# A change to a kernel

A Trainium2 kernel in Tile. Each change is traced through the code before it is run; then its result is given, and at the end why.

## The inputs

From the reference program:

~~~python
kernel_name = 'mk_conv_attn_hybrid_d4_conv_nhwc96_6cbbf9'
~~~

The reference program's inputs, by name, type and shape:

~~~text
x: float32 [4, 64, 64, 96]
L0_conv_W_in: float32 [384, 96]
L0_conv_conv_w: float32 [192, 192, 3, 3]
L0_conv_conv_b: float32 [192]
L0_conv_x_proj_w: float32 [38, 192]
L0_conv_dt_proj_w: float32 [192, 6]
L0_conv_dt_proj_b: float32 [192]
L0_conv_A_logs: float32 [192, 16]
L0_conv_Ds: float32 [192]
L0_conv_W_out: float32 [96, 192]
L1_conv_dw_kernel: float32 [3, 3, 1, 96]
L1_conv_dw_bias: float32 [96]
L1_conv_pw_kernel: float32 [1, 1, 96, 96]
L1_conv_pw_bias: float32 [96]
L1_conv_gamma: float32 [96]
L1_conv_beta: float32 [96]
L1_conv_moving_mean: float32 [96]
L1_conv_moving_var: float32 [96]
L2_attn_Wqkv: float32 [96, 288]
L2_attn_bqkv: float32 [288]
L2_attn_Wff: float32 [96, 96]
L2_attn_bff: float32 [96]
L2_ffn_W1: float32 [384, 96]
L2_ffn_b1: float32 [384]
L2_ffn_W2: float32 [96, 384]
L2_ffn_b2: float32 [96]
L3_attn_w1: float32 [192, 96]
L3_attn_bn1_gamma: float32 [192]
L3_attn_bn1_beta: float32 [192]
L3_attn_bn1_mean: float32 [192]
L3_attn_bn1_var: float32 [192]
L3_attn_r: float32 [192, 192]
L3_attn_i: float32 [192, 192]
L3_attn_rb: float32 [192]
L3_attn_ib: float32 [192]
L3_attn_w2: float32 [96, 192]
L3_attn_bn2_gamma: float32 [96]
L3_attn_bn2_beta: float32 [96]
L3_attn_bn2_mean: float32 [96]
L3_attn_bn2_var: float32 [96]
L3_ffn_W1: float32 [384, 96]
L3_ffn_b1: float32 [384]
L3_ffn_W2: float32 [96, 384]
L3_ffn_b2: float32 [96]
~~~

## The kernel

This version passes the check below. Parts that the changes do not touch are left out, as marked.

~~~python
from contextlib import ExitStack
from itertools import chain
import numpy as np
import concourse.bass as bass
import concourse.tile as tile
from concourse import mybir
from concourse._compat import with_exitstack
F32 = mybir.dt.float32
F16 = mybir.dt.float16
F8 = mybir.dt.float8e5
AF = mybir.ActivationFunctionType
ALU = mybir.AluOpType
PSUM = bass.MemoryType.PSUM
DRAM = bass.MemoryType.DRAM
NB = 4
HW = 64
L = HW * HW
C = 96
DI = 192
NS = 16
NG = DI // 8
RK = 6
BLK = 512
NBLK = L // BLK
# ... lines 25 to 29 left out
def tap_window(ky, kx, r0):
    dy, dx = ky - 1, kx - 1
    ra, rb = max(0, -dy - r0), min(RPB, HW - dy - r0)
    ca, cb = max(0, -dx), min(HW, HW - dx)
    return dy, dx, ra, rb, ca, cb
CH = 1024
NCH = L // CH
NEXT = "next"
LONG = "long"
class Region:
    def __init__(self, tc):
        self.tc, self.stack = tc, ExitStack()
    def sbuf(self, name):
        return self.stack.enter_context(self.tc.tile_pool(name=name, bufs=1, reuse_waits="tile"))
    def psum(self, name):
        return self.stack.enter_context(
            self.tc.tile_pool(name=name, bufs=1, space=PSUM, reuse_waits="tile")
        )
    def close(self):
        self.stack.close()
@with_exitstack
def layers(ctx: ExitStack, tc: tile.TileContext, a: dict, out):
    nc = tc.nc
    ca = ctx.enter_context(tc.tile_pool(name="a_const", bufs=1))
    cb = ctx.enter_context(tc.tile_pool(name="b_const", bufs=1))
    dr = ctx.enter_context(tc.tile_pool(name="dram", bufs=1, space=DRAM))
    ordered = [False]
    def const(name, shape, src, pool=None):
# ... lines 58 to 69 stand in the diff
    d4 = const("d4", [C, 2], a["ds"])
    nega = const("nega", [128, NG], a["a_logs"])
    nc.vector.tensor_scalar(d4, d4, 4.0, None, ALU.mult)
    nc.scalar.activation(nega, nega, AF.Exp)
    nc.vector.tensor_scalar(nega, nega, -1.0, None, ALU.mult)
    num = ca.tile([128, 4], F32, tag="num", name="num")
    for k, v in enumerate((1.0, -1.0, 1e-5, 1.5)):
        nc.vector.memset(num[:, k : k + 1], v)
    def dram(name, shape):
        return [dr.tile(shape, F32, tag=f"{name}{b}", name=f"{name}{b}") for b in range(NB)]
    delta_s = [dram("delta_s", [DI, L]), dram("deltaT_s", [DI, L])]
    du_s = [dram("du_s", [DI, L]), dram("duT_s", [DI, L])]
    bc_s = [dram("bc_s", [2 * NS, L]), dram("bcT_s", [2 * NS, L])]
    y_s = [dram("y_s", [DI, L]), dram("yT_s", [DI, L])]
    y2_s = dram("y2_s", [DI, L])
    ud_s = dram("ud_s", [DI, L])
    sz_s = dram("sz_s", [DI, L])
    x1 = dram("x1", [C, L])
    z_s = dram("z_s", [128, 3, N1 * N1])
    def natural_exp():
        ins = nc.scalar.preload_act_table_set("natural_log_exp_and_others")
        if not ordered[0]:
            tc.keep_in_program_order(ins)
    late = []
    def store(dst, src):
        late.append((dst, src))
    def flush():
        for dst, src in late:
# ... lines 98 to 149 stand in the diff
    us, xps, xbs, szs = {}, {}, {}, {}
    def bank_taker(pool, n):
        free = list(range(n))
        def take(name, rows=C, cols=BLK, held=()):
            while not free:
                yield NEXT
                if held:
                    yield from settle(held)
            k = free.pop(0)
            t = pool.tile([128, BLK], F32, tag=f"bank{k}", name=name)
            return t[:rows, :cols], lambda: free.append(k)
        return take
    def settle(held):
        while held:
            cost, f, args = held.pop()
            yield cost
            f(*args)
# ... lines 167 to 218 stand in the diff
                nc.sync.dma_start(
                    xb[:, : hi - lo, :],
                    x[:, lo * HW : hi * HW].rearrange("p (r w) -> p r w", w=HW),
                )
                return xb
            nxt = load_x(0)
            for i in range(NBLK):
                yield from until(lambda: i - 2 < count("conv") and i - 2 < count("z"))
# ... lines 227 to 230 left out
                xb = xbs[b, i] = nxt
                nc.scalar.activation(
                    xb[:, :n, :], xb[:, :n, :], AF.Identity, scale=gn[:, 0:1], bias=gn[:, 1:2]
                )
                xp = xps[b, i] = wk.tile([C, 2, RPB + 2, HW], F32, tag="xp", name="xp", bufs=2)
                for c in range(2):
                    for ra, rb in ((0, 5), (5, n)):
                        p, give = yield from take("p_xp", C, (rb - ra) * HW)
                        yield (0.8, 0, 0, 0)
                        nc.tensor.matmul(
                            p, lhsT=w_in[:, c * C : (c + 1) * C], rhs=xb[:, ra:rb, :],
# ... lines 242 to 245 left out
                        nc.scalar.copy(xp[:, c, ra:rb, :], p.rearrange("p (r w) -> p r w", w=HW))
                        give()
                done["project", b] = i + 1
                if i + 1 < NBLK:
                    yield from until(lambda: i - 1 < count("z"))
                    yield (0, 0, 0, 0, 1)
# ... lines 252 to 262 stand in the diff
                    nc.tensor.matmul(
                        p, lhsT=w_in[:, DI + c * C : DI + (c + 1) * C],
                        rhs=xb[:, r0 - lo : r0 - lo + RPB, :], start=True, stop=True,
# ... lines 266 to 268 left out
                    nc.scalar.copy(sz[:, c, :], p)
                    give()
                done["z", b] = i + 1
        def convolve():
            for i in range(NBLK):
                yield from until(lambda: i < count("project"))
                r0, lo, hi = rows_of(i)
                xp = xps.pop((b, i))
                for oc in range(2):
                    p, give = yield from take("p_conv")
                    pr = p.rearrange("p (r w) -> p r w", w=HW)
                    todo = [(t, kc) for t in conv_taps() for kc in range(2)]
                    for k, ((ky, kx), kc) in enumerate(todo):
# ... lines 282 to 284 left out
                        at = r0 + dy - lo
                        nc.tensor.matmul(
                            pr[:, ra:rb, ca_:cb_],
                            lhsT=conv_w[:, kc, ky * 3 + kx, oc * C : (oc + 1) * C],
                            rhs=xp[:, kc, at + ra : at + rb, ca_ + dx : cb_ + dx],
# ... lines 290 to 297 stand in the diff
                    yield (0, 0.68, 0, 0)
                    nc.scalar.activation(
                        u[:, oc, :], p, AF.Identity, bias=conv_b[:, oc : oc + 1]
                    )
                    give()
                done["u", b] = i + 1
        def k2(name, rows=C):
            return wk.tile([rows, BLK], F32, tag=name, name=name, bufs=2 * deep)
        soft = []
        def gates():
            for i in range(NBLK):
                yield from until(lambda: i < count("u") and i < count("z"))
                cols = slice(i * BLK, (i + 1) * BLK)
                u = us[b, i]
                sz = szs.pop((b, i))
                yield LONG
                flush()
# ... lines 315 to 322 left out
                for c in range(2):
                    ud = k2("ud")
# ... lines 325 to 357 left out
        def scan_inputs():
            for k in range(2 * NBLK):
# ... lines 360 to 362 left out
                e, r, w, lg, u = soft.pop(0)
                yield (0, 0, 1.25, 0)
                flush()
                done["back", b] = k // 2
                nc.gpsimd.tensor_tensor(w, w, e, ALU.subtract)
                yield (0, 0, 1.25, 0)
                nc.gpsimd.tensor_tensor(r, r, lg, ALU.add)
                yield (0, 0, 1.25, 0)
                nc.gpsimd.tensor_tensor(r, r, w, ALU.subtract)
                store(delta_s[0][b][rows, cols], r)
                yield (0, 0, 1.25, 0, 1.6)
                flush()
                nc.gpsimd.tensor_tensor(u, r, u, ALU.mult)
                store(du_s[0][b][rows, cols], u)
                done["soft" + str(c), b] = i + 1
            yield NEXT
            flush()
# ... lines 380 to 394 stand in the diff
            nxt.append(load_terms(k))
        yield NEXT
        yield NEXT
        sums = {}
        used = set()
        def gate(k, p, give, sz):
            nc.vector.tensor_tensor(sz, p, sz, ALU.mult)
            give()
            sums[k] = sz
        def add_up():
            held = []
# ... lines 406 to 412 stand in the diff
                for j, x in enumerate(nxt.pop(0)):
                    nc.tensor.matmul(p, lhsT=ident[:C, :C], rhs=x, start=(j == 0), stop=(j == 2))
                yield from settle(held)
                held.append(((0, 0, 0, 0.7), gate, (k, p, give, sz)))
                yield NEXT
                if k + 1 + ahead < 2 * NBLK:
                    yield (0, 0, 0, 0, 2.4)
                    nxt.append(load_terms(k + 1 + ahead))
            yield from settle(held)
        yield ("beside", add_up())
# ... lines 423 to 430 stand in the diff
                if c == 0:
                    p, give = yield from take("p_out")
                yield (0.9, 0, 0, 0)
                y = sums.pop(2 * i + c)
                nc.tensor.matmul(p, lhsT=w_out[:, c, :], rhs=y, start=(c == 0), stop=(c == 1))
                used.add(2 * i + c)
            yield NEXT
            yield (0, 0, 0, 0.7)
            nc.vector.tensor_tensor(xr, p, xr, ALU.add)
            give()
            yield NEXT
# ... lines 442 to 454 stand in the diff
    setup = ExitStack()
    tmp = setup.enter_context(tc.tile_pool(name="b_setup", bufs=4))
    tps = setup.enter_context(tc.tile_pool(name="b_setup_psum", bufs=1, space=PSUM))
    def scratch(name, shape):
        return tmp.tile(shape, F32, tag="w_tmp", name=name)
    def rsqrt(t, eps):
        nc.vector.tensor_scalar(t, t, eps, None, ALU.add)
        nc.scalar.activation(t, t, AF.Sqrt)
        nc.vector.reciprocal(t, t)
    pw = const("pw", [C, C], a["pw"], cb)
    dw = const("dw", [C, 9], a["dw"], cb)
    l1v = const("l1v", [C, 6], a["l1v"], cb)
    taps = cb.tile([C, 9, C], F32, tag="taps", name="taps")
    for t in range(9):
        nc.vector.tensor_scalar(taps[:, t, :], pw, dw[:, t : t + 1], None, ALU.mult)
    l1s = cb.tile([C, 2], F32, tag="l1s", name="l1s")
# ... lines 471 to 495 left out
        for k, shape in (("b1", [128, 3]), ("b2", [C, 1])):
# ... lines 497 to 511 left out
    nc.vector.tensor_tensor(bn1["mean"], bn1["mean"], bn1["gamma"], ALU.mult)
# ... lines 513 to 539 left out
    def evacuate(dst, src, relu=False):
# ... lines 541 to 543 left out
        elif relu:
            nc.vector.tensor_scalar(dst, src, 0.0, None, ALU.max)
        else:
            nc.vector.tensor_copy(dst, src)
    def add_to(dst, src):
        (nc.gpsimd if ordered[0] else nc.vector).tensor_tensor(dst, dst, src, ALU.add)
    def rest(b, take, deep):
        outer = Region(tc)
        t = outer.sbuf(f"t{b}").tile([C, L], F32, tag="t", name="t")
        ready = {}
        def count(stage):
            return ready.get(stage, 0)
        def layer1(wk):
            x3 = x1[b].rearrange("p (r w) -> p r w", w=HW)
            def load(i):
                r0, lo, hi = rows_of(i)
# ... lines 560 to 565 stand in the diff
            def finish(i, p, give):
                nc.scalar.activation(
                    t[:, blk(i)], p, AF.Identity, scale=l1s[:, 0:1], bias=l1s[:, 1:2]
                )
                give()
# ... lines 571 to 583 stand in the diff
                    nc.tensor.matmul(
                        p3[:, ra:rb, ca_:cb_], lhsT=taps[:, ky * 3 + kx, :],
                        rhs=x[:, at + ra : at + rb, ca_ + dx : cb_ + dx],
# ... lines 587 to 590 left out
                held.append(((0, 0.68, 0, 0), finish, (i, p, give)))
            yield NEXT
            yield from settle(held)
        def layernorm(wk, hold, dst, source, result, previous=None):
            def half_of(h):
                half = range(h * NBLK // 2, (h + 1) * NBLK // 2)
                yield from until(lambda: count(source) > half[0])
                yield from until(lambda: h == 0 or (result, "var", 0) in ready)
                pv, give_v = yield from take("p_var", 128)
                held, squares = [], []
                def variance():
                    i, sq = squares.pop(0)
                    at = 32 * (i - half[0])
# ... lines 604 to 612 left out
                for i in half:
                    yield from until(lambda: count(source) > i)
                    pm, give = yield from take("p_mean", C, held=held)
# ... lines 616 to 638 left out
                nc.vector.scalar_tensor_tensor(w, pv, 1e-5, w, ALU.add, ALU.mult)
                give_v()
                ready[result, "var", h] = True
# ... lines 642 to 644 left out
                (nc.gpsimd if ordered[0] else nc.vector).tensor_tensor(y, y, w, ALU.mult)
                yield NEXT
                yield NEXT
                def scale(i, pr, give):
                    kept = {} if dst.dtype == F32 else {"saturate": False}
                    nc.vector.tensor_tensor(dst[:, blk(i)], hold[:, blk(i)], pr, ALU.mult, **kept)
                    give()
                    ready[result] = i + 1
                held = []
# ... lines 654 to 660 stand in the diff
                yield from settle(held)
            return [half_of(0), half_of(1)]
        def attention(wk, ln):
            yield from until(lambda: count("ln_a") > 0)
            pg, give_g = yield from take("p_gram", C + 1, C + 1)
            before = None
            def gram(i, lt):
                for j in range(4):
                    nc.tensor.matmul(
                        pg, lhsT=lt[:, j, :], rhs=lt[:, j, :],
                        start=(i == 0 and j == 0), stop=(i == NBLK - 1 and j == 3),
                    )
            for i in range(NBLK):
                yield from until(lambda: count("ln_a") > i)
# ... lines 675 to 677 left out
                for j in range(4):
                    at = i * BLK + j * 128
# ... lines 680 to 691 left out
                return wk.tile([rows, cols], F32, tag="at", name=name, bufs=5)
            step = (0.5, 0.3, 0, 0)
# ... lines 694 to 724 left out
            def add(i, p, give):
# ... lines 726 to 739 left out
        def feed_forward(wk, weights, q, source, result, write=None):
# ... lines 741 to 743 left out
            def first():
                for i in range(NBLK):
# ... lines 746 to 765 left out
                    h = wk.tile([128, 3, BLK], F8, tag="h8", name="h8", bufs=2)
                    engine.tensor_copy(h, y, saturate=False)
                    hs[i] = h
            def second():
                for i in range(NBLK):
                    yield from until(lambda: i in hs)
# ... lines 772 to 774 left out
                    h = hs.pop(i)
                    for j in range(3):
                        nc.tensor.matmul(
                            p, lhsT=w2[:, j, :], rhs=h[:, j, :], start=(j == 0), stop=(j == 2)
                        )
# ... lines 780 to 786 stand in the diff
                    engine.tensor_tensor(t[:, blk(i)], t[:, blk(i)], z, ALU.add)
                    if write is not None:
                        write(i)
                    ready[result] = i + 1
                yield NEXT
                flush()
            return [second(), first()]
        def filter_in(wk, ln):
            ln3 = ln.rearrange("p (n1 n2) -> p n1 n2", n2=N1)
            def third(hc):
                hs = slice(hc * N1, (hc + 1) * N1)
                yield from until(lambda: count("hb") >= hc)
                hb = wk.tile([128, N1, N1], F32, tag="hb", name="hb")
                z = wk.tile([128, N1, N1], F32, tag="z", name="z")
                def gate(k, p, give):
# ... lines 802 to 849 left out
        def filter_mid(wk, os_):
            def load(k0):
                z = wk.tile([128, 3, 4, N1], F32, tag="zl", name="zl", bufs=3)
                nc.sync.dma_start(
                    z.rearrange("p h k c -> p h (k c)"), z_s[b][:, :, k0 * N1 : (k0 + 4) * N1]
                )
                tw = wk.tile([128, 4, 128], F32, tag="tw", name="tw", bufs=3)
                nc.sync.dma_start(tw, a["dft2"][:, k0 : k0 + 4, :])
                return z, tw
            nxt = [load(0), load(4)]
# ... lines 860 to 870 left out
            for k0 in range(0, N1 + 4, 4):
                if k0 < N1:
# ... lines 873 to 887 left out
                    for j in range(4):
                        at = N1 * (j % 2)
# ... lines 890 to 935 left out
        def filter_out(wk, vs):
            t3 = t.rearrange("p (n1 n2) -> p n2 n1", n2=N1)
            def load(n0):
                tw = wk.tile([128, 4, N1], F32, tag="itw", name="itw", bufs=3 * deep)
                nc.sync.dma_start(tw, a["idft2"][:, n0 : n0 + 4, :])
                return tw
            nxt = [load(0), load(4), load(8)]
            yield NEXT
            yield NEXT
            def add(n0, p, give):
# ... lines 946 to 971 left out
        wk = mid.sbuf(f"mid{b}")
# ... lines 973 to 981 left out
        inner = Region(tc)
        yield [filter_in(inner.sbuf(f"filter_in{b}"), ln)], [inner, normal]
        wide, inner = Region(tc), Region(tc)
        os_ = wide.sbuf(f"os{b}").tile([128, N1, C], F32, tag="os", name="os")
        yield [filter_mid(inner.sbuf(f"filter_mid{b}"), os_), shift()], [inner]
        vs = wide.sbuf(f"vs{b}").tile([128, N1, C], F32, tag="vs", name="vs")
        yield [filter_turn(os_, vs)], []
        inner = Region(tc)
        yield [filter_out(inner.sbuf(f"filter_out{b}"), vs)], [inner, wide]
        def write(i):
            store(out[:, b * L + i * BLK : b * L + (i + 1) * BLK], t[:, blk(i)])
        last = Region(tc)
        wk = last.sbuf(f"last{b}")
        hold = wk.tile([C, L], F32, tag="hold", name="hold")
        q8 = wk.tile([C, L], F8, tag="q8", name="q8")
        ready["t4"] = NBLK
        yield [
# ... lines 999 to 1037 stand in the diff
        return slice(q * CH, (q + 1) * CH)
    halves = [(b, o) for b in range(NB) for o in ((0, 1) if b < NB - 1 else (1, 0))]
    phases = [(b, g, o) for b, o in halves for g in range(NG)]
    N = len(phases)
    dls, Bs, Ss, reps, pys, yss = {}, {}, {}, {}, {}, {}
    def load_delta(n, q):
        if n < N:
            b, g, o = phases[n]
            t = dls[n, q] = big.tile([128, CH], F32, tag="dl", name="dl", bufs=5)
            nc.sync.dma_start(
                t, delta_s[o][b][g * 8 : g * 8 + 8, chunk(q)].unsqueeze(0).broadcast_to([NS, 8, CH])
            )
    def load_du(n, q):
        if n < N:
            b, g, o = phases[n]
            t = Bs[n, q] = big.tile([128, CH], F32, tag="B", name="B", bufs=8)
# ... lines 1054 to 1072 left out
            pa = ps.tile([128, CH], F32, tag="pa", name="pa", bufs=2)
# ... lines 1074 to 1076 left out
    def reduce(n, half):
        if n < 0:
            return
        py = pys[n, half] = ps.tile([128, BLK], F32, tag="py", name="py")
        for j in range(4):
            q, k = 2 * half + j // 2, j % 2
            nc.tensor.matmul(
                py[32 * j : 32 * j + 32, :], lhsT=red, rhs=Ss[n, q][:, k * BLK : (k + 1) * BLK],
                start=True, stop=True,
            )
    def result(n, half):
        if n >= 0:
            ys = yss[n, half] = big.tile([128, BLK], F32, tag="ys", name="ys", bufs=2)
            nc.scalar.copy(ys, pys.pop((n, half)))
    def store_result(n, half):
        if n < 0:
            return
        b, g, o = phases[n]
        ys = yss.pop((n, half))
        for j in range(4):
            i = 4 * half + j
# ... lines 1098 to 1183 stand in the diff
        load_delta(0, q)
        times_b(0, q)
    for q in range(NCH):
        load_rep(0, 1, q)
        load_du(1, q)
    with tc.manual_schedule():
        ordered[0] = True
        pa = decay(0, 0)
        for n in range(N + 1):
            h = n // NG
            end = n == N
            for q in range(NCH):
# ... lines 1196 to 1198 left out
                    load_delta(n + 1, 0)
                if n % NG == 0 and 0 < n < N and q > 0:
                    load_rep(h, 1, q - 1)
# ... lines 1202 to 1212 stand in the diff
                if end:
                    continue
                s = Ss[n, q] = big.tile([128, CH], F32, tag="S", name="S", bufs=5)
                nc.vector.tensor_tensor_scan(
                    s, pa, Bs[n, q], Ss[n, q - 1][:, CH - 1 : CH] if q else 0.0, ALU.mult, ALU.add
                )
                if q < 3:
# ... lines 1220 to 1235 stand in the diff
                if k > 0:
                    load_du(n + 2, k - 1)
                if n % NG == NG - 2:
# ... lines 1239 to 1245 left out
                nc.vector.tensor_tensor_scan(
                    pa[:, ::-1], pa[:, ::-1], Bs[n, q][:, ::-1],
                    edge if k else 0.0, ALU.mult, ALU.add,
                )
                if k < 3:
                    edge = big.tile([128, 1], F32, tag="edge", name="edge", bufs=2)
                    nc.vector.tensor_copy(edge, pa[:, 0:1])
                nc.vector.tensor_tensor(Ss[n, q], Ss[n, q], pa, ALU.add)
                if k > 0:
                    times_c(n, q + 1)
                if k == 3:
# ... lines 1257 to 1272 stand in the diff
    f = lambda v: np.ascontiguousarray(v)
    cols = lambda v, n: f(v.reshape(n, -1).T)
    o = {}
    o["xT"] = f(i["x"].reshape(NB * L, C).T)
    o["w_inT"] = f(i["L0_conv_W_in"].T)
    w = i["L0_conv_conv_w"].reshape(DI, 2, C, 9)
    o["convT"] = f(w.transpose(2, 1, 3, 0))
    o["conv_b"] = cols(i["L0_conv_conv_b"], 2)
    o["xprojT"] = f(i["L0_conv_x_proj_w"].reshape(RK + 2 * NS, 2, C).transpose(2, 1, 0))
    o["dt_wT"] = f(i["L0_conv_dt_proj_w"].T)
    o["dt_b"] = cols(i["L0_conv_dt_proj_b"], 2)
    o["a_logs"] = f(i["L0_conv_A_logs"].reshape(NG, 8, NS).transpose(2, 1, 0).reshape(128, NG))
    o["ds"] = cols(i["L0_conv_Ds"], 2)
    o["w_outT"] = f(i["L0_conv_W_out"].reshape(C, 2, C).transpose(2, 1, 0))
    ch = np.arange(C) // 3
    o["gavg"] = (ch[:, None] == ch[None, :]).astype(np.float32) / np.float32(3)
    o["red"] = (np.arange(128)[:, None] % 8 == np.arange(32)[None, :]).astype(np.float32)
# ... lines 1290 to 1300 stand in the diff
    o["dw"] = f(i["L1_conv_dw_kernel"].reshape(9, C).T)
    o["l1v"] = f(
        np.stack(
# ... lines 1304 to 1308 left out
    o["wk_a"] = f(np.concatenate([w[:, C : 2 * C], v[None, C : 2 * C]]))
    o["wv_a"] = f(np.concatenate([w[:, 2 * C :], v[None, 2 * C :]]))
# ... lines 1311 to 1329 left out
    turn = lambda k: np.exp(2j * np.pi * (k % L) / L)
    def pairs(m, axis):
# ... lines 1332 to 1344 left out
def kernel(**inputs):
# ... lines 1346 to 1349 left out
    for name, v in host_layout({k: np.asarray(v) for k, v in inputs.items()}).items():
        arrays[f"in_{name}"] = v
        args[name] = nc.dram_tensor(
# ... lines 1353 to 1359 left out
~~~

## The check

Each version is built for the chip and then run in the instruction-level simulator with its race detector on. The run must end, and the outputs must be finite and agree with the reference within bounds. A version can fail by a data race, a semaphore race, a deadlock, NaN or inf, wrong values, a read of memory that it has not written, or a refusal by the build. The simulator fills memory that was never written with NaN and refuses most reads of bytes that still belong to an earlier tile. Tile gives a tile its slot at its first write; tiles of one tag take their slots in the order in which the code first writes them, while other ready work may be reordered; a deadlock over slots is found when the kernel is built.

## Change 1, to the kernel above

~~~diff
--- before.py
+++ after.py
@@ -58,12 +58,7 @@
         t = (pool or ca).tile(shape, F32, tag=name, name=name)
         nc.sync.dma_start(t, src)
         return t
-    gavg = const("gavg", [C, C], a["gavg"])
-    w_in = const("w_in", [C, 2 * DI], a["w_inT"])
-    conv_w = const("conv_w", [C, 2, 9, DI], a["convT"])
     conv_b = const("conv_b", [C, 2], a["conv_b"])
-    xproj = const("xproj", [C, 2, RK + 2 * NS], a["xprojT"])
-    dt_w = const("dt_w", [RK, DI], a["dt_wT"])
     dt_b = const("dt_b", [C, 2], a["dt_b"])
     w_out = const("w_out", [C, 2, C], a["w_outT"])
     red = const("red", [128, 32], a["red"])
@@ -98,52 +93,38 @@
             nc.sync.dma_start(dst, src)
         late.clear()
     done = {}
-    def turn(pool, pairs, roomy):
-        width = CH if roomy else CH // 4
+    def turn(side, pairs):
+        width = L // 16
         w = width // HW
-        def load(k):
-            src = pairs[k][0]
-            t = pool.tile([C, L], F32, tag="turn", name="turn", bufs=2 if roomy else 1)
-            nc.sync.dma_start(t[: src.shape[0], :], src)
-            return t
-        def copy(o, t, q):
-            nc.scalar.copy(
-                o.rearrange("p (w h) -> p w h", h=HW),
-                t.rearrange("p (h w) -> p w h", w=HW)[:, q * w : (q + 1) * w, :],
-            )
-        nxt = None
-        for k, (src, dst) in enumerate(pairs):
-            if nxt is None:
-                yield (0, 0, 0, 0, 6.3)
-                nxt = load(k)
-                for _ in range(5):
-                    yield NEXT
-            t, nxt = nxt, None
-            if roomy and k + 1 < len(pairs):
-                yield (0, 0, 0, 0, 6.3)
-                nxt = load(k + 1)
+        t = side[:, :L]
+        for src, dst in pairs:
             n = src.shape[0]
+            yield (0, 0, 0, 0, 6.3)
+            nc.sync.dma_start(t[:n, :], src)
+            for _ in range(5):
+                yield NEXT
             for q in range(L // width):
                 yield (0, 1.94 * width / CH, 0, 0, 6.3 * width / L)
+                o = side[:n, L + (q % 2) * width : L + (q % 2 + 1) * width]
+                nc.scalar.copy(
+                    o.rearrange("p (w h) -> p w h", h=HW),
+                    t[:n, :].rearrange("p (h w) -> p w h", w=HW)[:, q * w : (q + 1) * w, :],
+                )
+                store(dst[:, q * width : (q + 1) * width], o)
+                yield NEXT
                 flush()
-                o = pool.tile([C, width], F32, tag="turned", name="turned", bufs=3 if roomy else 2)
-                copy(o[:n, :], t[:n, :], q)
-                store(dst[:, q * width : (q + 1) * width], o[:n, :])
-                if not roomy:
-                    yield NEXT
-                    flush()
-                    yield NEXT
-        yield NEXT
-        flush()
     def halves_of(src, dst):
         return [(src[k * C : (k + 1) * C, :], dst[k * C : (k + 1) * C, :]) for k in range(2)]
-    def turns(pool, b, roomy):
+    def turns(side, b):
+        yield from until(lambda: done.get(("back", b), 0) == NBLK)
         pairs = [(bc_s[0][b], bc_s[1][b])]
         for s in (delta_s, du_s):
             pairs += halves_of(s[0][b], s[1][b])
-        yield from turn(pool, pairs, roomy)
-    def turn_back(pool, b, roomy):
-        yield from turn(pool, halves_of(y_s[1][b], y2_s[b]), roomy)
+        yield from turn(side, pairs)
+        done["turns", b] = True
+    def turn_back(side, b):
+        yield from until(lambda: ("columns", b) in done)
+        yield from turn(side, halves_of(y_s[1][b], y2_s[b]))
     def rows_of(i):
         r0 = RPB * i
         return r0, max(r0 - 1, 0), min(r0 + RPB + 1, HW)
@@ -167,52 +148,60 @@
     def until(ready):
         while not ready():
             yield NEXT
-    def before_scans(b, wk, take, deep=1, more=0, prev=None):
+    kept = []
+    norm = {}
+    def group_norm(wk, take, images, ready):
+        n = len(images)
+        mv = ca.tile([C, n, 2], F32, tag=f"mv{n}", name="mv")
+        held = []
+        yield from until(ready)
+        for k, b in enumerate(images):
+            stats = wk.tile([C, NBLK, 6], F32, tag="stats", name="stats", bufs=2)
+            for i in range(NBLK):
+                xs = wk.tile([C, BLK], F32, tag="xs", name="xs", bufs=4)
+                nc.sync.dma_start(xs, a["xT"][:, b * L + i * BLK : b * L + (i + 1) * BLK])
+                nc.vector.bn_stats(stats[:, i, :], xs)
+                if i % 2 == 1 and n > 1:
+                    yield NEXT
+            nc.vector.bn_aggr(mv[:, k, :], stats.rearrange("p a b -> p (a b)"))
+        gn, d = (ca.tile([C, k, n], F32, tag=f"gn{k}{n}", name="gn") for k in (2, 3))
+        mean, var, t = (d[:, k, :] for k in range(3))
+        gavg = kept[0]
+        pm, give = yield from take("pm", C, n)
+        nc.tensor.matmul(pm, lhsT=gavg, rhs=mv[:, :, 0], start=True, stop=True)
+        nc.vector.tensor_copy(mean, pm)
+        give()
+        nc.vector.tensor_tensor(t, mv[:, :, 0], mean, ALU.subtract)
+        nc.vector.tensor_tensor(t, t, t, ALU.mult)
+        nc.vector.tensor_tensor(t, t, mv[:, :, 1], ALU.add)
+        pv, give = yield from take("pv", C, n)
+        nc.tensor.matmul(pv, lhsT=gavg, rhs=t, start=True, stop=True)
+        nc.vector.tensor_scalar(var, pv, 1e-5, None, ALU.add)
+        give()
+        nc.scalar.activation(var, var, AF.Sqrt)
+        natural_exp()
+        nc.vector.reciprocal(gn[:, 0, :], var)
+        nc.vector.tensor_tensor(gn[:, 1, :], mean, gn[:, 0, :], ALU.mult)
+        nc.vector.tensor_scalar(gn[:, 1, :], gn[:, 1, :], -1.0, None, ALU.mult)
+        for k, b in enumerate(images):
+            norm[b] = gn[:, :, k]
+    def before_scans(b, wk, take, deep=1, prev=None):
         x = a["xT"][:, b * L : (b + 1) * L]
-        xs_tag = "xs" if more else "ud"
+        if prev is None:
+            kept[:] = [
+                const("gavg", [C, C], a["gavg"], wk),
+                const("w_in", [C, 2 * DI], a["w_inT"], wk),
+                const("conv_w", [C, 2, 9, DI], a["convT"], wk),
+                const("xproj", [C, 2, RK + 2 * NS], a["xprojT"], wk),
+                const("dt_w", [RK, DI], a["dt_wT"], wk),
+            ]
+        gavg, w_in, conv_w, xproj, dt_w = kept
         def count(stage):
             before = NBLK if prev is None else done[stage, prev]
             return done.get((stage, b), 0) + before - NBLK
         def project():
-            stats = wk.tile([C, NBLK, 6], F32, tag="stats", name="stats")
-            held = []
-            for i in range(NBLK + 2):
-                if i >= 2:
-                    yield (0, 0, 0, 0.7)
-                    nc.vector.bn_stats(stats[:, i - 2, :], held[i - 2])
-                else:
-                    yield NEXT
-                if i < NBLK:
-                    yield (0, 0, 0, 0, 0.8)
-                    held.append(wk.tile([C, BLK], F32, tag=xs_tag, name="xs", bufs=2 * deep))
-                    nc.sync.dma_start(held[i], x[:, i * BLK : (i + 1) * BLK])
-            mv = wk.tile([C, 2], F32, tag="mv", name="mv")
-            nc.vector.bn_aggr(mv, stats.rearrange("p a b -> p (a b)"))
-            gn = wk.tile([C, 4], F32, tag="gn", name="gn", bufs=2)
-            pm, give = yield from take("pm", C, 1)
-            nc.tensor.matmul(pm, lhsT=gavg, rhs=mv[:, 0:1], start=True, stop=True)
-            yield NEXT
-            yield (0.5, 0.3, 1, 0)
-            nc.scalar.copy(gn[:, 2:3], pm)
-            give()
-            nc.gpsimd.tensor_tensor(gn[:, 3:4], mv[:, 0:1], gn[:, 2:3], ALU.subtract)
-            nc.gpsimd.tensor_tensor(gn[:, 3:4], gn[:, 3:4], gn[:, 3:4], ALU.mult)
-            nc.gpsimd.tensor_tensor(gn[:, 3:4], gn[:, 3:4], mv[:, 1:2], ALU.add)
-            pv, give = yield from take("pv", C, 1)
-            nc.tensor.matmul(pv, lhsT=gavg, rhs=gn[:, 3:4], start=True, stop=True)
-            yield NEXT
-            yield (0, 0, 0, 0.2)
-            nc.vector.tensor_scalar(gn[:, 3:4], pv, 1e-5, None, ALU.add)
-            give()
-            yield NEXT
-            yield LONG
-            nc.scalar.activation(gn[:, 3:4], gn[:, 3:4], AF.Sqrt)
-            natural_exp()
-            yield NEXT
-            yield (0, 0, 1, 0.2)
-            nc.vector.reciprocal(gn[:, 0:1], gn[:, 3:4])
-            nc.gpsimd.tensor_tensor(gn[:, 1:2], gn[:, 2:3], gn[:, 0:1], ALU.mult)
-            nc.gpsimd.tensor_scalar(gn[:, 1:2], gn[:, 1:2], -1.0, None, ALU.mult)
+            yield from until(lambda: b in norm and count("z") > -2)
+            gn = norm[b]
             def load_x(i):
                 _, lo, hi = rows_of(i)
                 xb = wk.tile([C, RPB + 2, HW], F32, tag="xb", name="xb", bufs=2)
@@ -252,11 +241,11 @@
                     nxt = load_x(i + 1)
         def project_z():
             for i in range(NBLK):
-                yield from until(lambda: (b, i) in xbs and i - deep - more < count("gate"))
+                yield from until(lambda: (b, i) in xbs and i - deep < count("gate"))
                 yield NEXT
                 r0, lo, hi = rows_of(i)
                 xb = xbs.pop((b, i))
-                sz = szs[b, i] = wk.tile([C, 2, BLK], F32, tag="sz", name="sz", bufs=deep + more)
+                sz = szs[b, i] = wk.tile([C, 2, BLK], F32, tag="sz", name="sz", bufs=deep)
                 for c in range(2):
                     p, give = yield from take("p_z")
                     yield (1, 0, 0, 0)
@@ -290,8 +279,8 @@
                             start=(k == 0), stop=(k == len(todo) - 1),
                         )
                     if oc == 0:
-                        yield from until(lambda: i - 2 - more < count("back"))
-                        u = us[b, i] = wk.tile([C, 2, BLK], F32, tag="u", name="u", bufs=2 + more)
+                        yield from until(lambda: i - 2 < count("back"))
+                        u = us[b, i] = wk.tile([C, 2, BLK], F32, tag="u", name="u", bufs=2)
                     else:
                         done["conv", b] = i + 1
                     yield NEXT
@@ -380,15 +369,16 @@
             done["back", b] = NBLK
             yield NEXT
         return [scan_inputs(), gates(), convolve(), project_z(), project()]
-    def post(wk, take, b, ahead):
-        def load(name, src, k, bufs):
+    def post(place, take, b, ahead):
+        yield from until(lambda: ("scans", b) in done)
+        def load(name, src, k):
             i, c = divmod(k, 2)
-            t = wk.tile([C, BLK], F32, tag=name, name=name, bufs=bufs)
+            t = place(name, k)
             nc.sync.dma_start(t, src[b][c * C : (c + 1) * C, i * BLK : (i + 1) * BLK])
             return t
         def load_terms(k):
             terms = (("y_in", y_s[0]), ("u_in", ud_s), ("y2_in", y2_s))
-            return [load(name, src, k, 1 + ahead) for name, src in terms]
+            return [load(name, src, k) for name, src in terms]
         nxt = []
         for k in range(1 + ahead):
             yield (0, 0, 0, 0, 2.4)
@@ -406,7 +396,7 @@
             for k in range(2 * NBLK):
                 yield from until(lambda: k < 2 or k - 2 in used)
                 yield (0, 0, 0, 0, 0.8)
-                sz = load("sz_in", sz_s, k, 2)
+                sz = load("sz_in", sz_s, k)
                 p, give = yield from take("p_y", C, held=held)
                 yield (2.4, 0, 0, 0)
                 flush()
@@ -423,8 +413,7 @@
         for i in range(NBLK):
             cols = slice(i * BLK, (i + 1) * BLK)
             p = None
-            flush()
-            xr = wk.tile([C, BLK], F32, tag="xr", name="xr", bufs=ahead)
+            xr = place("xr", i)
             nc.sync.dma_start(xr, a["xT"][:, b * L + i * BLK : b * L + (i + 1) * BLK])
             for c in range(2):
                 yield from until(lambda: 2 * i + c in sums)
@@ -442,13 +431,13 @@
             yield (0, 0.63, 0, 0, 1.6)
             nc.scalar.activation(xr, xr, AF.Relu)
             store(x1[b][:, cols], xr)
-        yield NEXT
-        flush()
-        yield NEXT
+            yield NEXT
+            flush()
+            done["x1", b] = i + 1
     ident = const("ident", [128, 128], a["ident"], cb)
     mean_w = const("mean_w", [C, 32], a["mean_w"], cb)
     centre = const("centre", [C, C], a["centre"], cb)
-    pick = const("pick", [128, 4, C], a["pick"], cb)
+    pick = const("pick", [128, C], a["pick"], cb)
     head_mask = const("head_mask", [C, C], a["head_mask"], cb)
     dft1 = const("dft1", [128, 2, N1], a["dft1"], cb)
     idft1 = const("idft1", [128, 2, N1], a["idft1"], cb)
@@ -560,6 +549,9 @@
                 x = wk.tile([C, RPB + 2, HW], F32, tag="x", name="x", bufs=2)
                 nc.sync.dma_start(x[:, : hi - lo, :], x3[:, lo:hi, :])
                 return x
+            def arrived(i):
+                return done.get(("x1", b), 0) >= min(i + 2, NBLK)
+            yield from until(lambda: arrived(0))
             nxt = load(0)
             yield NEXT
             held = []
@@ -571,13 +563,17 @@
                 ready["t1"] = i + 1
             for i in range(NBLK):
                 r0, lo, hi = rows_of(i)
-                x = nxt
+                if nxt is None:
+                    yield from until(lambda: arrived(i))
+                    nxt = load(i)
+                    yield NEXT
+                x, nxt = nxt, None
                 p, give = yield from take("p_l1", C, held=held)
                 p3 = p.rearrange("p (r w) -> p r w", w=HW)
                 for k, (ky, kx) in enumerate(conv_taps()):
                     if k % 3 == 0:
                         yield (2.4, 0, 0, 0, 0 if k else 1)
-                        if k == 0 and i + 1 < NBLK:
+                        if nxt is None and i + 1 < NBLK and arrived(i + 1):
                             nxt = load(i + 1)
                     dy, dx, ra, rb, ca_, cb_ = tap_window(ky, kx, r0)
                     at = r0 + dy - lo
@@ -654,7 +650,8 @@
                 for i in half:
                     pr, give = yield from take("p_rstd", C, held=held)
                     yield (1, 0, 0, 0)
-                    nc.tensor.matmul(pr, lhsT=pick[:, i - half[0], :], rhs=y, start=True, stop=True)
+                    at = slice(32 * (i - half[0]), 32 * (i - half[0]) + 32)
+                    nc.tensor.matmul(pr, lhsT=pick[at, :], rhs=y[at, :], start=True, stop=True)
                     yield from settle(held)
                     held.append(((0, 0, 0, 0.7), scale, (i, pr, give)))
                 yield NEXT
@@ -780,7 +777,7 @@
                     yield NEXT
                     yield (0, 1.1, 1.3, 0, 0.8 if write else 0)
                     flush()
-                    z = wk.tile([C, BLK], F16, tag="z16", name="z16", bufs=2)
+                    z = wk.tile([C, BLK], F16, tag="z16", name="z16")
                     nc.scalar.copy(z, p)
                     give()
                     nc.scalar.activation(z, z, AF.Identity, bias=b2)
@@ -999,39 +996,30 @@
             *feed_forward(wk, ffn3, q8, "q8_3", "t5", write),
             *layernorm(wk, hold, q8, "t4", "q8_3"),
         ], [last, outer]
-    def within(name, make):
+    def main_lane(take):
         region = Region(tc)
-        yield from make(region.sbuf(name))
-        yield NEXT
-        region.close()
-    def surroundings(b, take):
-        ahead = {0: (1, 2), 1: (3,)}.get(b, ())
-        def after():
-            yield from within(f"back{b}", lambda wk: turn_back(wk, b - 1, not ahead))
-            yield from within(f"post{b}", lambda wk: post(wk, take, b - 1, 1 if ahead else 2))
-        if b == 0:
-            yield [within("turn0", lambda wk: turns(wk, 0, True))], []
-            region = Region(tc)
-            wk = region.sbuf("pre12")
-            yield [
-                chain(*pair)
-                for pair in zip(*(before_scans(k, wk, take, 1, 1, j and ahead[0] or None) for j, k in enumerate(ahead)))
-            ], [region]
-        else:
-            region = Region(tc)
-            wk = region.sbuf(f"pre{ahead[0]}") if ahead else None
-            streams = [g for k in ahead for g in before_scans(k, wk, take)]
-            yield [after(), *streams], [region]
-        for k in ahead:
-            yield [within(f"turn{k}", lambda wk: turns(wk, k, True))], []
-        if b > 0:
-            yield from rest(b - 1, take, 1)
-    def last_back():
-        yield [within("back_last", lambda wk: turn_back(wk, NB - 1, True))], []
+        wk = region.sbuf("pre")
+        images = [before_scans(b, wk, take, prev=b - 1 if b > 1 else None) for b in range(1, NB)]
+        yield [chain(*parts) for parts in zip(*images)], [region]
+        for b in range(NB - 1):
+            yield from rest(b, take, 1)
+    def side_lane(take, side):
+        def place(name, k):
+            at = 8 if name == "xr" else 2 * ("y_in", "u_in", "y2_in", "sz_in").index(name) + k % 2
+            return side[:, at * BLK : (at + 1) * BLK]
+        steps = [turns(side, 0), turns(side, 1), turn_back(side, 0), post(place, take, 0, 1)]
+        steps += [turns(side, 2), turns(side, 3), turn_back(side, 1), post(place, take, 1, 1)]
+        steps += [turn_back(side, 2), post(place, take, 2, 1), turn_back(side, 3)]
+        for s in steps:
+            yield [s], []
     def tail():
         region = Region(tc)
         take = bank_taker(region.psum("tail_psum"), 8)
-        yield [within("tail_post", lambda wk: post(wk, take, NB - 1, 2))], []
+        inner = Region(tc)
+        wk = inner.sbuf("tail_post")
+        def place(name, k):
+            return wk.tile([C, BLK], F32, tag=name, name=name, bufs=3)
+        yield [post(place, take, NB - 1, 2)], [inner]
         yield from rest(NB - 1, take, 2)
         region.close()
     def chunk(q):
@@ -1098,86 +1086,99 @@
             nc.sync.dma_start(
                 y_s[o][b][g * 8 : g * 8 + 8, i * BLK : (i + 1) * BLK], ys[32 * j : 32 * j + 8, :]
             )
-    stages = []
-    streams = []
-    closing = []
+    lanes = []
+    class Lane:
+        def __init__(self, stages):
+            self.stages, self.streams, self.closing = stages, [], []
+        def live(self):
+            while not self.streams:
+                for r in self.closing:
+                    r.close()
+                self.closing = []
+                got = next(self.stages, None)
+                if got is None:
+                    return False
+                for g in got[0]:
+                    self.launch(g)
+                self.closing = got[1]
+            return True
+        def launch(self, gen):
+            s = [gen, None]
+            self.advance(s)
+            if s[1] is not None:
+                self.streams.append(s)
+        def advance(self, s):
+            s[1] = next(s[0], None)
+            while isinstance(s[1], tuple) and s[1][0] == "beside":
+                self.launch(s[1][1])
+                s[1] = next(s[0], None)
     credit = [0.0] * 5
     gains = [
-        (3, 1.6, 0.2, 0.4, 1), (3, 1.2, 0.8, 0.4, 1), (1, 1.8, 0.8, 0.4, 1), (3, 1.8, 0.8, 0.4, 1),
-        (3, 2.6, 2.2, 0.4, 1), (3, 2.0, 0.8, 0.4, 1), (3, 2.0, 0.8, 0.4, 1), (1, 2.0, 0.8, 0.4, 1),
+        (3, 1.6, 0.2, 0.8, 1.2), (3, 1.2, 0.8, 0.8, 1.2),
+        (1, 1.8, 0.8, 0.8, 1.2), (3, 1.8, 0.8, 0.8, 1.2),
+        (3, 2.6, 2.2, 0.8, 1.2), (3, 2.0, 0.8, 0.8, 1.2),
+        (3, 2.0, 0.8, 0.8, 1.2), (1, 2.0, 0.8, 0.8, 1.2),
     ]
     cap = (4.0, 3.4, 2.6, 1.4, 4.0)
-    def advance(s):
-        s[1] = next(s[0], None)
-        while isinstance(s[1], tuple) and s[1][0] == "beside":
-            launch(s[1][1])
-            s[1] = next(s[0], None)
-    def launch(gen):
-        s = [gen, None]
-        advance(s)
-        if s[1] is not None:
-            streams.append(s)
-    def begin(gens, regions):
-        for g in gens:
-            launch(g)
-        closing.extend(regions)
-    def stage():
-        while not streams:
-            for r in closing:
-                r.close()
-            closing.clear()
-            if not stages:
-                return False
-            got = next(stages[0], None)
-            if got is None:
-                stages.pop(0)
-            else:
-                begin(*got)
-        return True
     def pieces(step):
         for e in range(5):
             credit[e] = min(cap[e], credit[e] + gains[step][e])
-        if not stage():
-            return
-        for s in list(streams):
-            while s[1] is not None:
-                if s[1] == NEXT:
-                    advance(s)
-                    break
-                if s[1] == LONG:
-                    if step != 4:
+        for lane in list(lanes):
+            if not lane.live():
+                lanes.remove(lane)
+                continue
+            for s in list(lane.streams):
+                while s[1] is not None:
+                    if s[1] == NEXT:
+                        lane.advance(s)
                         break
-                    cost = (0, 5.0, 0, 0)
-                else:
-                    cost = s[1]
-                    if any(c > 0 and credit[e] < min(c, cap[e]) - 0.5 for e, c in enumerate(cost)):
-                        break
-                for e in range(len(cost)):
-                    credit[e] -= cost[e]
-                advance(s)
-            if s[1] is None:
-                streams.remove(s)
-    def drain():
+                    if s[1] == LONG:
+                        if step != 4:
+                            break
+                        cost = (0, 5.0, 0, 0)
+                    else:
+                        cost = s[1]
+                        if any(
+                            c > 0 and credit[e] < min(c, cap[e]) - 0.5 for e, c in enumerate(cost)
+                        ):
+                            break
+                    for e in range(len(cost)):
+                        credit[e] -= cost[e]
+                    lane.advance(s)
+                if s[1] is None:
+                    lane.streams.remove(s)
+    def drain(lanes):
         idle = 0
-        while stage():
+        lanes = list(lanes)
+        while lanes:
             idle += 1
-            assert idle < 3000, [(g[0].__name__, g[1], g[0].gi_frame.f_locals) for g in streams]
-            for s in list(streams):
-                while s[1] is not None:
-                    last = s[1]
-                    advance(s)
-                    if last == NEXT:
-                        break
-                if s[1] is None:
-                    streams.remove(s)
+            assert idle < 9000, [(g[0].__name__, g[1]) for x in lanes for g in x.streams]
+            for lane in list(lanes):
+                if not lane.live():
+                    lanes.remove(lane)
+                    continue
+                for s in list(lane.streams):
+                    while s[1] is not None:
+                        last = s[1]
+                        lane.advance(s)
+                        if last == NEXT:
+                            break
+                    if s[1] is None:
+                        lane.streams.remove(s)
     head = Region(tc)
-    begin(before_scans(0, head.sbuf("pre0"), bank_taker(head.psum("head_psum"), 8), 2), [head])
-    drain()
+    wk = head.sbuf("pre0")
+    take = bank_taker(head.psum("head_psum"), 8)
+    streams = before_scans(0, wk, take, 2)
+    streams.insert(0, group_norm(wk, take, (0,), lambda: True))
+    streams.append(group_norm(wk, take, (1, 2, 3), lambda: done.get(("conv", 0), 0) > 1))
+    drain([Lane(iter([(streams, [head])]))])
     core = ExitStack()
     big = core.enter_context(tc.tile_pool(name="scan", bufs=1))
     ps = core.enter_context(tc.tile_pool(name="scan_psum", bufs=1, space=PSUM))
     beside = Region(tc)
     take = bank_taker(beside.psum("beside_psum"), 3)
+    side = big.tile([C, 9 * BLK], F32, tag="side", name="side")
+    lanes += [Lane(side_lane(take, side)), Lane(main_lane(take))]
     for q in range(NCH):
         load_rep(0, 0, q)
         load_du(0, q)
@@ -1202,11 +1203,10 @@
                 later = decay(n, q + 1) if q < 3 else decay(n, 2)
                 if q == 0:
                     times_c(n - 1, 0)
+                if q == 1:
                     result(n - 1, 1)
-                if q == 1:
+                if q == 2:
                     store_result(n - 1, 1)
-                if q == 3:
-                    result(n - 1, 0)
                 times_b(n + 1, q)
                 if q == 2:
                     reduce(n - 1, 0)
@@ -1220,16 +1220,21 @@
                     pa = later
                 pieces(q)
             if end:
+                result(n - 1, 0)
                 store_result(n - 1, 0)
                 break
             if n % NG == 0 and n > 0:
                 load_rep(h, 1, 3)
-            if n % (2 * NG) == 1:
-                stages.append(surroundings(phases[n][0], take))
-            if n == N - NG + 1:
-                stages.append(last_back())
+            if n % NG == 1 and n > 1:
+                b, o = halves[h - 1]
+                if o == 1:
+                    done["columns", b] = True
+                if o == 1 and b < NB - 1:
+                    done["scans", b] = True
             for k, q in enumerate(reversed(range(NCH))):
                 if k == 0:
+                    result(n - 1, 0)
+                if k == 1:
                     store_result(n - 1, 0)
                 if k < 3:
                     load_delta(n + 1, 1 + k)
@@ -1257,16 +1262,15 @@
                     reduce(n, 1)
                 pieces(4 + k)
             pa = later
-            if n % (2 * NG) == 2 * NG - 4:
-                b = phases[n][0] + 1
-                if b < NB:
-                    assert done.get(("back", b), 0) == NBLK, (n, done)
-        drain()
+            if n % NG == NG - 4 and h + 1 < len(halves):
+                b, o = halves[h + 1]
+                assert done.get(("turns", b)) if o else done.get(("back", b)) == NBLK, (n, done)
+        done["scans", NB - 1] = True
+        drain(lanes)
     ordered[0] = False
     beside.close()
     core.close()
-    stages.append(tail())
-    drain()
+    drain([Lane(tail())])
 def kernel_body(tc: tile.TileContext, a: dict, out):
     layers(tc, a, out)
 def host_layout(i):
@@ -1290,11 +1294,7 @@
     o["ident"] = np.eye(128, dtype=np.float32)
     o["mean_w"] = np.full((C, 32), 1.0 / C, np.float32)
     o["centre"] = (np.eye(C) - 1.0 / C).astype(np.float32)
-    o["pick"] = f(
-        np.broadcast_to(
-            (np.arange(128)[:, None] == 32 * np.arange(4)[None, :])[:, :, None], (128, 4, C)
-        ).astype(np.float32)
-    )
+    o["pick"] = f(np.broadcast_to((np.arange(128) % 32 == 0)[:, None].astype(np.float32), (128, C)))
     head = np.arange(C) // 16
     o["head_mask"] = (head[:, None] == head[None, :]).astype(np.float32) * np.float32(16**-0.5)
     o["pw"] = f(i["L1_conv_pw_kernel"].reshape(C, C))
~~~

### Trace

1. Hunks in order.
- gavg, w_in, conv_w, xproj and dt_w leave `ca` and are loaded into `wk` inside `before_scans` (`kept`).
- `turn` works in one tile `side`: `t = side[:, :L]`, two output pieces of `width = L // 16`.
- New `group_norm` replaces the statistics in `project` (tags stats, xs, mv{n}, gn{k}{n}; banks pm, pv).
- `more` is removed: sz bufs=deep, u bufs=2.
- `post` takes buffers from `place`, flushes per block and sets `done["x1", b]`.
- pick becomes [128, C]; the p_rstd matmul uses 32-partition slices.
- `layer1` waits on `arrived`; z16 drops to one slot.
- `main_lane`, `side_lane`, `Lane`; `side` [C, 9*BLK] in pool "scan".
- `result` and `store_result` move; `done["columns"]` and `done["scans"]` are set in the scan loop.

2. turn bounds. width = 256, w = 4, q = 0..15. o lies at columns 4096..4352 or 4352..4608, and 9*512 = 4608, so both fit. For q=0 the copy writes o and `store` queues it; `yield NEXT; flush()` traces the DMA before q=2 rewrites that piece. Tile therefore records write, read, write on one tile. For bc_s, n = 32 on the load, the copy and the store alike.

3. post on `side`. y_in uses pieces 0/1, u_in 2/3, y2_in 4/5, sz_in 6/7, xr 8. Is a piece reloaded before it is read? With ahead=1, k=0 and 1 load first. `load_terms(k + 2)` has the parity of k and is traced after the three matmuls of k. sz of k waits for `k - 2 in used`, added after the w_out matmul. xr of block i+1 loads after `flush()` of block i. The pieces hold. In the tail, bufs=3 covers three live term tiles.

4. group_norm operands. mv is [96,n,2], gn [96,2,n], d [96,3,n]. Tags gn21, gn31, gn23, gn33, mv1, mv3 are distinct. `bn_aggr` writes every mv[:, k, :] before the pm matmul. `mean` is written before `t` reads it, and var before `reciprocal`. `tensor_copy(mean, pm)` has one PSUM input. `before_scans(0, ...)` is a plain function, so `kept` is filled before the first group_norm starts. These tiles are in `ca` and outlive `head`.

5. kept. The second group_norm reads `kept[0]` during the head drain, while kept still names pre0 tiles. `main_lane` runs only from the first `lane.live()`; b=1 has prev None and reloads all five into "pre", and b=2,3 reuse them until that region closes. `count` reads `done[stage, prev]` only once the chained stream of prev has ended and set its key.

6. DRAM order from the flags. phases run by halves (0,0),(0,1),(1,0),(1,1),(2,0),(2,1),(3,1),(3,0), 24 groups each, N=192. At n=49, h=2, halves[1]=(0,1): columns 0 and scans 0 are set. The last group of that half is n=47. `store_result(47, 1)` is traced at n=48, q=2, and `store_result(47, 0)` at n=48, k=1, both before n=49. At n=169, halves[6]=(3,1) sets columns 3. scans 3 is set after the loop. `arrived(i)` needs x1 blocks up to i+1, which covers the halo row, and the flag follows `flush()`.

7. Moved result, tag py. `reduce` takes `ps.tile(..., tag="py")` in a bufs=1 pool. Order in trip n: `result(n-1,1)` at q=1, `reduce(n-1,0)` at q=2, `result(n-1,0)` at k=0, `reduce(n,1)` at k=3. Each copy out precedes the next allocation. ys (bufs=2): written q=1, stored q=2; written k=0, stored k=1. At the end trip the added `result(n - 1, 0)` precedes its store. PSUM: pa 2×2 banks, py 1, beside 3, total 8.

8. The asserts. At n=20, halves[1] has o=1, so `done["turns", 0]` must be set. turns has 5 pairs of about 1+5+16 steps, roughly 110 to 190 calls, against 21×8 = 168 `pieces` calls. Per q the costs are 0.485 ACT and 0.39 DMA. The credit test needs only min(c, cap) − 0.5, which is negative for both, so a q passes each call unless credit is below about zero. The side lane is served first. The load cost 6.3 needs credit 3.5 and leaves a debt of about −2.8, repaid at 1.2 per call inside the five NEXT steps. The main lane spends the same credit, so the margin cannot be closed exactly; about 120 calls looks enough. At n=44 back 1 must be complete, at n=68 turns 1, at n=92 back 2, and at n=116 turns 2. At n=140 turns 3 must be done, and it follows turns 2 directly. At n=116 the side lane has done turn_back 0 and post 0 after n=49 and turns 2 after back 2. These depend on yields in lines left out.

9. Does the side lane deadlock at trace time? turns(2) waits on back 2 from the main lane's first stage, which needs nothing from the side lane. rest(0) waits on x1 0 from post 0, which comes earlier in `steps`. Banks are taken with `held` settled. No cycle shows in the printed lines.

10. Region closing. Only the main lane opens Regions now, and `side` sits in `big`, opened before them. Pool order stays nested as in `rest`.

11. pick matmul, a new operand form. For i − half[0] = 0..3, lhsT is `pick[at, :]` [32,96] and rhs `y[at, :]` [32,512], starting at partitions 0, 32, 64, 96. pick row 32j is all ones and the other 31 rows are zero, so row 32j of y is broadcast, as the old `pick[:, j, :]` did. The old matmul read all 128 partitions of y, so the bytes are written. The Trainium skill, TensorE: Matmul & The Clock Gate, allows row tiles at 0/32/64/96 matching the operands' start, which both share.

12. Do row tiles collide in a bank? The Trainium skill, PSUM — Partial Sum Buffer, says two writes from different row tiles of one tiling mode into one bank and quadrant at the same time raise a collision. Each pr is a fresh tile from `take`. A bank index returns to `free` only in `scale`, after the VectorE read of pr is traced. A later matmul into that bank gets a new tile of tag bank{k} and follows the release of the old tile, hence the read, hence the earlier matmul. Consecutive row tiles land in different banks because the previous pr is still in `held` or already read.

13. z16 at one slot: copy, activation and add are traced together in `second`, so the next tile waits only on that add. SBUF: `side` adds 18 KiB for the scan, and about 16 KiB of constants leave `ca`. The total cannot be formed from the printed lines.

14. No fault is certain. The possible ones are build-time: an SBUF overflow or one of the progress asserts of step 8. The riskiest new access is the row-tiled write into pr, closed by `give()` in `scale` coming after the read. The reuse of `side` is closed by `flush()` after each store. The forecast is a pass.

Verdict before the run: it passes the check (chance of passing: 66 in 100).

### Result

The version passed the check.

## Why change 1 passed

A near version deadlocked:

~~~text
DeadlockException: Deadlock detected!
Tile xs_6830 (needed by I-6831, InstDMACopy from kernel.py::178) is waiting for a slot of tag 'ud' of pool 'pre' (bufs=2); all of that tag's slots are held by ud_6823, ud_6825.
Tile pa_6868 (needed by I-6869, InstActivation from kernel.py::1064) is waiting for a slot of tag 'pa' (without tag= or offset=, a tile's tag is its name) of pool 'scan_psum' (bufs=2); all of that tag's slots are held by pa_6837, pa_6854.
Tile p_z_6885 (needed by I-6886, InstMatmult from kernel.py::253) is waiting for a slot of tag 'bank0' of pool 'beside_psum' (bufs=1); all of that tag's slots are held by p_dt_6864.
[cut]
~~~

From that version to this one:

~~~diff
--- before.py
+++ after.py
@@ -150,4 +150,40 @@
             yield NEXT
     kept = []
+    norm = {}
+    def group_norm(wk, take, images, ready):
+        n = len(images)
+        mv = ca.tile([C, n, 2], F32, tag=f"mv{n}", name="mv")
+        held = []
+        yield from until(ready)
+        for k, b in enumerate(images):
+            stats = wk.tile([C, NBLK, 6], F32, tag="stats", name="stats", bufs=2)
+            for i in range(NBLK):
+                xs = wk.tile([C, BLK], F32, tag="xs", name="xs", bufs=4)
+                nc.sync.dma_start(xs, a["xT"][:, b * L + i * BLK : b * L + (i + 1) * BLK])
+                nc.vector.bn_stats(stats[:, i, :], xs)
+                if i % 2 == 1 and n > 1:
+                    yield NEXT
+            nc.vector.bn_aggr(mv[:, k, :], stats.rearrange("p a b -> p (a b)"))
+        gn, d = (ca.tile([C, k, n], F32, tag=f"gn{k}{n}", name="gn") for k in (2, 3))
+        mean, var, t = (d[:, k, :] for k in range(3))
+        gavg = kept[0]
+        pm, give = yield from take("pm", C, n)
+        nc.tensor.matmul(pm, lhsT=gavg, rhs=mv[:, :, 0], start=True, stop=True)
+        nc.vector.tensor_copy(mean, pm)
+        give()
+        nc.vector.tensor_tensor(t, mv[:, :, 0], mean, ALU.subtract)
+        nc.vector.tensor_tensor(t, t, t, ALU.mult)
+        nc.vector.tensor_tensor(t, t, mv[:, :, 1], ALU.add)
+        pv, give = yield from take("pv", C, n)
+        nc.tensor.matmul(pv, lhsT=gavg, rhs=t, start=True, stop=True)
+        nc.vector.tensor_scalar(var, pv, 1e-5, None, ALU.add)
+        give()
+        nc.scalar.activation(var, var, AF.Sqrt)
+        natural_exp()
+        nc.vector.reciprocal(gn[:, 0, :], var)
+        nc.vector.tensor_tensor(gn[:, 1, :], mean, gn[:, 0, :], ALU.mult)
+        nc.vector.tensor_scalar(gn[:, 1, :], gn[:, 1, :], -1.0, None, ALU.mult)
+        for k, b in enumerate(images):
+            norm[b] = gn[:, :, k]
     def before_scans(b, wk, take, deep=1, prev=None):
         x = a["xT"][:, b * L : (b + 1) * L]
@@ -165,43 +201,6 @@
             return done.get((stage, b), 0) + before - NBLK
         def project():
-            stats = wk.tile([C, NBLK, 6], F32, tag="stats", name="stats")
-            held = []
-            for i in range(NBLK + 2):
-                if i >= 2:
-                    yield (0, 0, 0, 0.7)
-                    nc.vector.bn_stats(stats[:, i - 2, :], held[i - 2])
-                else:
-                    yield NEXT
-                if i < NBLK:
-                    yield (0, 0, 0, 0, 0.8)
-                    held.append(wk.tile([C, BLK], F32, tag="ud", name="xs", bufs=2 * deep))
-                    nc.sync.dma_start(held[i], x[:, i * BLK : (i + 1) * BLK])
-            mv = wk.tile([C, 2], F32, tag="mv", name="mv")
-            nc.vector.bn_aggr(mv, stats.rearrange("p a b -> p (a b)"))
-            gn = wk.tile([C, 4], F32, tag="gn", name="gn", bufs=2)
-            pm, give = yield from take("pm", C, 1)
-            nc.tensor.matmul(pm, lhsT=gavg, rhs=mv[:, 0:1], start=True, stop=True)
-            yield NEXT
-            yield (0.5, 0.3, 1, 0)
-            nc.scalar.copy(gn[:, 2:3], pm)
-            give()
-            nc.gpsimd.tensor_tensor(gn[:, 3:4], mv[:, 0:1], gn[:, 2:3], ALU.subtract)
-            nc.gpsimd.tensor_tensor(gn[:, 3:4], gn[:, 3:4], gn[:, 3:4], ALU.mult)
-            nc.gpsimd.tensor_tensor(gn[:, 3:4], gn[:, 3:4], mv[:, 1:2], ALU.add)
-            pv, give = yield from take("pv", C, 1)
-            nc.tensor.matmul(pv, lhsT=gavg, rhs=gn[:, 3:4], start=True, stop=True)
-            yield NEXT
-            yield (0, 0, 0, 0.2)
-            nc.vector.tensor_scalar(gn[:, 3:4], pv, 1e-5, None, ALU.add)
-            give()
-            yield NEXT
-            yield LONG
-            nc.scalar.activation(gn[:, 3:4], gn[:, 3:4], AF.Sqrt)
-            natural_exp()
-            yield NEXT
-            yield (0, 0, 1, 0.2)
-            nc.vector.reciprocal(gn[:, 0:1], gn[:, 3:4])
-            nc.gpsimd.tensor_tensor(gn[:, 1:2], gn[:, 2:3], gn[:, 0:1], ALU.mult)
-            nc.gpsimd.tensor_scalar(gn[:, 1:2], gn[:, 1:2], -1.0, None, ALU.mult)
+            yield from until(lambda: b in norm and count("z") > -2)
+            gn = norm[b]
             def load_x(i):
                 _, lo, hi = rows_of(i)
@@ -1170,5 +1169,8 @@
     wk = head.sbuf("pre0")
     take = bank_taker(head.psum("head_psum"), 8)
-    drain([Lane(iter([(before_scans(0, wk, take, 2), [head])]))])
+    streams = before_scans(0, wk, take, 2)
+    streams.insert(0, group_norm(wk, take, (0,), lambda: True))
+    streams.append(group_norm(wk, take, (1, 2, 3), lambda: done.get(("conv", 0), 0) > 1))
+    drain([Lane(iter([(streams, [head])]))])
     core = ExitStack()
     big = core.enter_context(tc.tile_pool(name="scan", bufs=1))
~~~

The weak place is `main_lane`, which chains images 1 to 3 in one pool, "pre". The `project` of one image therefore starts while `gates` of the image before still takes `k2("ud")` tiles.

The near version loaded the statistics input with `tag="ud", name="xs", bufs=2 * deep`, which is two slots at deep=1. The message shows the rule: tiles of one tag share its slots. xs_6830 waits for tag 'ud' while ud_6823 and ud_6825 hold both. Their release likely needs stores that `flush()` issues behind that load on the sync queue under `manual_schedule`; the readers of `ud` are left out. pa_6868 and p_z_6885 likely stall behind it.

The original kernel avoided this with `xs_tag = "xs" if more else "ud"`. Its chained pair ran with more=1. Tag "ud" was borrowed only where one image had its pool to itself (images 0 and 3), and its statistics precede its `gates`.

This version removes the statistics load from `project`, which now waits on `b in norm and count("z") > -2`. `group_norm` uses `tag="xs"` with `bufs=4` and traces `bn_stats` straight after each load, so no slot waits on later work. Both calls run in the head `drain`, in "pre0", before the scans. The results stay in `ca`. The chip: not run.

The trace in hindsight. No step tested slot sharing between chained images; step 4 never examines `tag="xs"`, the deciding line.

- Step 5, "only once the chained stream of prev has ended": `project` of image 2 reads `done["z", 1]` while that stream may still run, hence `count("z") > -2`.
- Step 9, "Banks are taken with `held` settled": `take` settles `held` only when `free` is empty, and calls such as `take("p_z")` pass none.
- Step 10, "Only the main lane opens Regions": `head`, `beside` and `tail` do too; it holds between the two lanes.
- Step 12, "land in different banks": with `free` empty, `take` settles `held` and can reuse that bank, ordered by the read in `scale`.

Step 8 rested on left-out yields and a guess, "about 120 calls". The pass settles its asserts and step 13's space, not row-tile behaviour on the chip.

To carry over. When a change chains several images through one pool so that their stages overlap, list the tags that two stages share and check that no load waits for a slot whose holder is released only by work written after it.
